# A change to a kernel

A Trainium2 kernel in Tile. Each change is traced through the code before it is run; then its result is given, and at the end why.

## The inputs

From the reference program:

~~~python
kernel_name = 'mk_decoder_postln_d2_seqx_r4_07ccd0'
~~~

The reference program's inputs, by name, type and shape:

~~~text
x: float32 [16, 128, 256]
ctx_1024: float32 [16, 128, 256]
mask_Bx1x1xS2_if1: int32 [16, 1, 1, 128]
L0_attn_c_attn_w: float32 [768, 256]
L0_attn_c_attn_b: float32 [768]
L0_attn_q2l_w: float32 [32, 16]
L0_attn_q2l_b: float32 [32]
L0_attn_kv2l_w: float32 [32, 16]
L0_attn_kv2l_b: float32 [32]
L0_attn_l2o_w: float32 [16, 32]
L0_attn_l2o_b: float32 [16]
L0_attn_wqk_w: float32 [32, 32]
L0_attn_wqk_b: float32 [32]
L0_attn_cproj_w: float32 [256, 256]
L0_attn_cproj_b: float32 [256]
L0_xattn_Wq: float32 [256, 256]
L0_xattn_bq: float32 [256]
L0_xattn_Wk: float32 [256, 256]
L0_xattn_bk: float32 [256]
L0_xattn_Wv: float32 [256, 256]
L0_xattn_bv: float32 [256]
L0_xattn_ln_gamma: float32 [256]
L0_xattn_ln_beta: float32 [256]
L0_ffn_w_gate: float32 [704, 256]
L0_ffn_w_up: float32 [704, 256]
L0_ffn_w_down: float32 [256, 704]
L1_attn_w_attn: float32 [512, 256]
L1_attn_b_attn: float32 [512]
L1_attn_w_k2: float32 [256, 256]
L1_attn_b_k2: float32 [256]
L1_attn_w_proj: float32 [256, 256]
L1_attn_b_proj: float32 [256]
L1_xattn_Wq: float32 [256, 256]
L1_xattn_bq: float32 [256]
L1_xattn_Wk: float32 [256, 256]
L1_xattn_bk: float32 [256]
L1_xattn_Wv: float32 [256, 256]
L1_xattn_bv: float32 [256]
L1_xattn_Wo: float32 [256, 256]
L1_xattn_bo: float32 [256]
L1_xattn_W1: float32 [256, 1024]
L1_xattn_b1: float32 [1024]
L1_xattn_W2: float32 [1024, 256]
L1_xattn_b2: float32 [256]
L1_xattn_g1: float32 [256]
L1_xattn_be1: float32 [256]
L1_xattn_g2: float32 [256]
L1_xattn_be2: float32 [256]
L1_ffn_weight: float32 [256, 256]
L1_ffn_bias: float32 [256]
~~~

## The kernel

This version passes the check below. Parts that the changes do not touch are left out, as marked.

~~~python
from contextlib import ExitStack
import concourse.bass as bass
import concourse.tile as tile
from concourse import mybir
from concourse._compat import with_exitstack
F32 = mybir.dt.float32
BF16 = mybir.dt.bfloat16
I32 = mybir.dt.int32
U32 = mybir.dt.uint32
AF = mybir.ActivationFunctionType
ALU = mybir.AluOpType
AX = mybir.AxisListType
B, T, D, H, HD, LAT = 16, 128, 256, 16, 16, 32
P = 128
NS = 6
W3 = 3 * 4
VW = HD + 1
FF = 704
NFC = 6
HID = 1024
EPS = 1e-5
COLS = [
    ("qkv", 6), ("x0q", 2), ("a1q", 4), ("a1k", 4), ("a1k2", 4), ("x1q", 4), ("x1k", 4), ("b1", 8),
# ... lines 24 to 30 left out
BIASES = [
    ("qkv", 0, 0, 512), ("x0q", 0, 128, 256), ("a1qk", 0, 256, 512), ("a1k2", 0, 384, 256), ("x1q", 2, 384, 256),
# ... lines 33 to 38 left out
    at, out = 0, {}
# ... lines 40 to 45 left out
ARRAYS = [
    ("xT", (P, 2, B * T)), ("x", (B, T, D)), ("ctxT", (P, 2, B * T)), ("mask", (1, B * T)),
# ... lines 48 to 51 left out
    ("w_x0q", (P, 2, D)), ("w_x0kv", (P, 2, 2 * D)),
# ... lines 53 to 58 left out
class Clock:
    def __init__(self):
        self.free = dict(PE=0.0, V=0.0, S=0.0, GP=0.0, Q=1.0)
# ... lines 62 to 67 stand in the diff
        return max((self.wrote.get(self.key(i), ("", 0.0))[1] + 0.06 for i in ins), default=0.0) - begin
    @staticmethod
    def key(ap):
        t = getattr(ap, "tensor", None)
        return getattr(t, "name", None) if t is not None else getattr(ap, "name", None)
    def run(self, eng, out, ins, cost, after=0.0):
        at = self.free[eng]
        k = self.key(out)
        for by, when in (self.wrote.get(k, (eng, 0.0)), self.read.get(k, (eng, 0.0))):
            at = max(at, when + 0.06 if by != eng else 0.0)
        for i in ins:
            by, when = self.wrote.get(self.key(i), (eng, 0.0))
            at = max(at, when + 0.06 if by != eng or eng == "GP" else 0.0)
        end = at + cost
        self.free[eng] = end
        for i in ins:
            self.read[self.key(i)] = max((eng, end), self.read.get(self.key(i), (eng, 0.0)), key=lambda t: t[1])
        self.wrote[k] = (eng, end + after)
        self.last = max(self.last, end + after)
# ... lines 87 to 92 stand in the diff
    n = 1
    for s in ap.shape[1:]:
        n *= s
    return n
class Timed:
    def __init__(self, clock, name, engine):
        self._c, self._n, self._e = clock, name, engine
        self.engine = engine.engine
        self.filler = None
    def fill(self, out, ins):
        bank = self._c.fresh.pop(Clock.key(out), None)
        if bank is None or self.filler is None:
# ... lines 105 to 107 left out
        for _ in range(int(0.7 * self._c.wait(out, ins) / cost)):
            self._c.run("PE", bank, (), cost, 0.17)
            self._e.matmul(bank, lhsT=lhsT, rhs=rhs, start=True, stop=True)
    def _cost(self, op, out, ins, silu=False):
# ... lines 112 to 126 left out
        if self._n == "S":
            cost = 0.175 + n * 0.00081 + 0.09 * columns
            if op == "activation":
                table = "silu" if silu else "exp"
# ... lines 131 to 134 left out
        if self._n == "V":
            if op == "reciprocal":
                return 0.16 + n * 0.0062, 0.0
            if any("ps" in str(Clock.key(i)) for i in ins) or op in ("tensor_reduce", "bn_stats"):
# ... lines 139 to 147 left out
    def __getattr__(self, op):
        f = getattr(self._e, op)
        def call(*args, **kw):
# ... lines 151 to 154 left out
            self._c.run(self._n, aps[0], aps[1:], cost, after)
# ... lines 156 to 158 left out
def decoder_kernel(ctx: ExitStack, tc: tile.TileContext, a: dict, out: bass.AP):
    nc = tc.nc
    clock = Clock()
    V, S, PE, GP = (
        Timed(clock, n, e) for n, e in (("V", nc.vector), ("S", nc.scalar), ("PE", nc.tensor), ("GP", nc.gpsimd))
    )
    const = ctx.enter_context(tc.tile_pool(name="const", bufs=1))
    own = ctx.enter_context(tc.tile_pool(name="own", bufs=1))
    wk = ctx.enter_context(tc.tile_pool(name="wk", bufs=2))
    sm = ctx.enter_context(tc.tile_pool(name="sm", bufs=4))
    ps_s = ctx.enter_context(tc.tile_pool(name="ps_s", bufs=1, space=bass.MemoryType.PSUM))
    ps_p = ctx.enter_context(tc.tile_pool(name="ps_p", bufs=4, space=bass.MemoryType.PSUM))
    turns = {}
    def turn(name, n):
# ... lines 173 to 183 stand in the diff
        return t
    def mine(s, tag, shape, name, dtype=F32):
        return ring(own, f"{tag}{s}", 1, shape, dtype, name)
    w = {}
    def load(name, queue, shape=None, src=None):
        w[name] = const.tile(list(shape or a[name].shape), F32, tag=name, name=name)
        queue.dma_start(out=w[name], in_=a[name] if src is None else src)
        clock.load(w[name], 4 * _cols(w[name]))
    def load_heads(name, at=0, n=H, queue=nc.sync):
        if name not in w:
            w[name] = const.tile([P, 2, a[name].shape[2] // 2], F32, tag=name, name=name)
        src = a[name][:, :, 32 * at : 32 * (at + n)].rearrange("p k (h d) -> p k h d", d=32)
        for kc in range(2):
            queue.dma_start(
                out=w[name][:, kc, HD * at : HD * (at + n)].rearrange("p (h d) -> p h d", d=HD),
                in_=src[:, kc, :, :HD],
            )
            clock.load(w[name], 4 * HD * n, True)
    incoming = {}
    def load_input(b):
        s = b % NS
        t = mine(s, f"x{turn(f'x{s}', 2)}_", [P, 2, P], f"xT_in_{b}")
        nc.sync.dma_start(out=t, in_=a["xT"][:, :, b * T : (b + 1) * T])
        if b < 3:
            clock.load(t, 8 * P)
        else:
            arrives(t)
        incoming[b] = t
    def arrives(t):
        clock.wrote[clock.key(t)] = ("Q", max(clock.free["PE"], clock.free["Q"]) + 2.5)
    def raw(pool, tag, shape, src, queue, **kw):
        t = pool.tile(list(shape), F32, tag=tag, name=f"raw_{tag}", **kw)
        queue.dma_start(out=t, in_=src)
        clock.load(t, 4 * _cols(t))
        return t
    ctx.enter_context(tc.manual_schedule(engines={PE.engine, V.engine, S.engine, GP.engine, nc.sync.engine}))
# ... lines 220 to 226 left out
    raw_v = raw(wk, "e", (P, 2, D), a["w_qkv"][:, :, 2 * D :], nc.scalar, bufs=4)
    brow = own.tile([P, NB - 896], F32, tag="A3", name="brow")
    GP.memset(brow, 0.0)
# ... lines 230 to 234 left out
    clock.load(brow, 4 * 512 * 12 // P, True)
    raw_l2o = raw(own, "C3", (P, 4 * VW), a["w_l2o"], nc.sync)
    load_input(1)
    raws = {"w_gate": [], "w_up": []}
    for name, at, tag, n in (
        ("w_gate", 0, "e", 2), ("w_gate", 2, "A", 2), ("w_gate", 4, "B", 2),
        ("w_up", 0, "C", 2), ("w_up", 2, "D", 2), ("w_up", 4, "t2", 2),
    ):
        src = a[name][:, at : at + n, :]
        if tag in ("e", "t2"):
            t = raw(wk, tag, (P, n, D), src, nc.sync, bufs=4 if tag == "e" else 3)
        else:
            t = raw(own, f"{tag}{NS - 1}", (P, n, D), src, nc.sync)
# ... lines 248 to 251 left out
    for name in ("w_x0kv", "w_x0q", "blk"):
# ... lines 253 to 258 left out
        at = ROW[name]
        return rows[:, at.start - NADD : at.stop - NADD]
    ident = const.tile([P, P], F32, tag="ident", name="ident")
    GP.memset(ident, 0.0)
    GP.affine_select(
        out=ident, in_=ident, compare_op=ALU.not_equal, fill=1.0, base=0, pattern=[[-1, P]], channel_multiplier=1
    )
    unit = const.tile([P, 32], F32, tag="unit", name="unit")
    V.tensor_reduce(unit, ident.rearrange("p (r i) -> p i r", i=32), AX.X, ALU.add)
# ... lines 268 to 278 left out
    for i, name in enumerate(starts):
        if i % 2 == 0:
            pair = own.tile([P, 2, P], F32, tag=("v", "y", "yT", "x0_", "x1_")[i // 2] + str(NS - 1), name="wide")
        wides[name] = pair[:, i % 2, :]
    def widen(name):
        at = starts[name]
        columns = cols[:, at : at + 8 : 2] if isinstance(name, tuple) else cols[:, at : at + 4]
        GP.tensor_copy(
# ... lines 287 to 290 left out
    GP.memset(ones3, 1.0)
    ident_b = const.tile([P, P], BF16, tag="ident_b", name="ident_b")
    GP.tensor_copy(ident_b, ident)
    wqk_b = const.tile([P, 1], F32, tag="wqk_b", name="wqk_b")
    GP.tensor_scalar(wqk_b, col("wqk"), LAT**-0.5, None, ALU.mult)
    causal = const.tile([P, 5, 64], BF16, tag="causal", name="causal")
    for i in range(0, 5, 2):
        n = min(2, 5 - i)
        cm = wk.tile([P, 2, 64], F32, tag="bd", name="cm", bufs=1)
        GP.memset(cm, 0.0)
        GP.affine_select(
# ... lines 302 to 304 left out
        GP.tensor_copy(causal[:, i : i + n, :], cm[:, :n, :])
    causal = causal.rearrange("p a b -> p (a b)")
    maxima = [const.tile([P, 4, 32], BF16, tag=f"maxima{i}", name=f"maxima{i}") for i in range(2)]
    for t in maxima:
        GP.memset(t, 0.0)
    spare = list(maxima)
    half = const.tile([P, 1], F32, tag="half", name="half")
    GP.memset(half, -0.5)
    pick = const.tile([P, 4], BF16, tag="pick", name="pick")
    pick_f = const.tile([P, 4], F32, tag="pick_f", name="pick_f")
    V.tensor_reduce(pick_f, unit[:, :W3].rearrange("p (i c) -> p c i", c=4), AX.X, ALU.add)
# ... lines 316 to 318 left out
    for i, term in ((1, -1753088.0), (2, -2560.0)):
        V.scalar_tensor_tensor(terms, unit[:, i : i + 1], term, terms, ALU.mult, ALU.add)
    parity, parity_half = (const.tile([P, 2], F32, tag=n, name=n) for n in ("parity", "parity_half"))
    for o in range(2):
        V.tensor_reduce(
            parity[:, o : o + 1], ident.rearrange("p (g o d) -> p o g d", o=2, d=HD)[:, o], AX.XY, ALU.add
        )
    dense = [const.tile([P, P], F32, tag=f"dense{o}", name=f"dense{o}") for o in range(2)]
    for o, t in enumerate(dense):
        GP.memset(t, 0.0)
        GP.tensor_copy(
            t[:, 64 * o : 64 * o + 64].rearrange("p (r d) -> p r d", d=HD),
            ident.rearrange("p (r d) -> p r d", d=32)[:, :, :HD],
# ... lines 332 to 335 left out
    GP.memset(strict, 1.0)
    GP.affine_select(
        out=strict, in_=strict, compare_op=ALU.is_gt, fill=0.0, base=0, pattern=[[1, P]], channel_multiplier=-1
    )
    GP.tensor_scalar(parity_half, parity, 0.5, None, ALU.mult)
    rows = const.tile([P, NROW - NADD], F32, tag="rows", name="rows")
    nc.gpsimd.dma_start(out=rows, in_=a["rows"][:, NADD:].partition_broadcast(P))
    clock.load(rows, 4 * (NROW - NADD))
    l2o = own.tile([P, H * VW], F32, tag="B3", name="l2o")
    nc.gpsimd.dma_start(out=l2o, in_=a["rows"][:, ROW["l2o"]].partition_broadcast(P))
    clock.load(l2o, 4 * H * VW)
    def psum(pool, tag, shape, name, dtype=F32):
        t = ring(pool, tag, 4, [P, 512], F32, "ps_" + name)
        clock.fresh[Clock.key(t)] = t[:, :]
# ... lines 350 to 358 left out
            v = v.rearrange("p (a b c) -> p a b c", b=shape[1], c=shape[2])
        return v
    def bank(shape, name, dtype=F32):
# ... lines 362 to 369 stand in the diff
            t = work("silu", 1, [P, n], "term", BF16)
            S.copy(t, left)
            to = dst if i == 1 else work("fC", 1, [P, n], "left")
            V.scalar_tensor_tensor(to, t, later[:, i : i + 1], left, ALU.mult, ALU.add)
            left = to
    bts = [
        (at, const.tile([P, n], BF16, tag=f"bt{at}", name=f"bt{at}"))
        for at, n in ((0, P), (P, 3 * P), (4 * P, 3 * P), (7 * P, NB - 7 * P))
    ]
    def bt(at, n):
        first, t = [i for i in bts if i[0] <= at][-1]
        return t[:, at - first : at - first + n]
    def bias_block(p, name, spread):
# ... lines 383 to 385 left out
        else:
            PE.matmul(p, lhsT=wides[name], rhs=ident, start=True, stop=True)
    def bias_blocks(*blocks):
        at, n = blocks[0][0], len(blocks)
        p = bank((n, P), f"bias_{at}")
        for i, (_, name, spread) in enumerate(blocks):
            bias_block(p[:, i, :], name, spread)
        t = work("t2", 3, [P, n * P], f"bias_{at}")
        S.copy(t, p)
        three_terms(bt(at, n * P), t, n * P)
    bias_blocks((0, "qkv", False))
    PE.filler = (ident_b, ones3.unsqueeze(1).to_broadcast([P, 4, P]))
    place = {name: (g, c, n) for name, g, c, n in BIASES}
    three_terms(bt(896, NB - 896), brow, NB - 896)
    g, c, n = place["a1p"]
    twice = bt(c, n)[32 * g : 32 * g + 32, :]
    GP.tensor_scalar(twice, twice, 2.0, None, ALU.mult)
    bl = const.tile([P, H * VW], BF16, tag="bl", name="bl")
    def bias_row(p, name, waits=()):
        PE.fill(p, waits)
        if name == "l2o":
            g, src = 0, bl
        else:
            g, c, n = place[name]
# ... lines 410 to 446 stand in the diff
        PE.matmul(p, lhsT=bt(c, P), rhs=sel[:, g : g + n // P, :], start=True, stop=False)
        for c in range(p.shape[1]):
            for kc in range(2):
                PE.matmul(
                    p[:, c, :], lhsT=weight[:, kc, c * P : (c + 1) * P], rhs=rhs[:, kc, :], start=False,
                    stop=(kc == 1 and c == p.shape[1] - 1),
                )
# ... lines 454 to 458 left out
    def by_groups(ss, lhsT, rhs, start, stop):
        for c in range(4):
            for r in range(4):
                PE.matmul(ss[:, r, c, :], lhsT=lhsT(r, c), rhs=rhs(r, c), start=start, stop=stop and c == 3)
    def quad(name):
        t = ring(ps_s, "s", 1, [P, 4, 512], F32, "ps_" + name)
        clock.fresh[Clock.key(t)] = t[:, 0, :]
        return t.rearrange("p r (c n) -> p r c n", n=P)
    def by_parity(dst, p):
        for o in range(2):
            S.activation(dst[:, 2 * o : 2 * o + 2, :], p, AF.Identity, scale=parity[:, o : o + 1])
    def attention(b, s, q, k, v, masked, name):
# ... lines 471 to 473 left out
        def begin(ss, transposed_):
            for g in range(4 if masked is None else 0):
                for r in range(4):
                    at = 96 + 32 * (r - g)
                    PE.matmul(
                        ss[rs[g], r, :, :], lhsT=ident_b[rs[r], rs[r]],
                        rhs=causal[rs[r], at : at + P].unsqueeze(1).to_broadcast([32, 4, P]), start=True, stop=False,
                    )
            for r in range(4):
                if masked is not None:
                    m = masked[32 * r : 32 * r + 3, :]
                    o = ones3[32 * r : 32 * r + 3, :]
                    PE.matmul(
                        ss[:, r], lhsT=m if transposed_ else o,
                        rhs=(o if transposed_ else m).unsqueeze(1).to_broadcast([3, 4, P]), start=True, stop=False,
                    )
        yield "PE", "quad", "mx", q, k
# ... lines 491 to 510 stand in the diff
        st = quad(f"st_{name}")
        if masked is not None:
            begin(st, True)
        w3 = [slice(32 * r, 32 * r + W3) for r in range(4)]
        PE.fill(st, [mT])
        for c in range(4):
            for r in range(4):
                PE.matmul(st[:, r, c, :], lhsT=k[rs[r], c, :], rhs=q[rs[r], c % nq, :], start=masked is None, stop=False)
            for r in range(4):
                PE.matmul(
# ... lines 521 to 537 stand in the diff
                h = 8 * (c % 2) + 2 * r + c // 2 if pairs else 8 * (r // 2) + 2 * c + r % 2
                PE.matmul(
                    yp[32 * c : 32 * c + 32, r if pairs else 2 * (r % 2) + r // 2, :], lhsT=v[:, h * VW : h * VW + 32], rhs=e[r][:, c, :],
# ... lines 541 to 552 stand in the diff
        y = mine(s, "y", [P, D], f"y_{name}")
        V.tensor_tensor(
            y.rearrange("p (b i d) -> p b i d" if pairs else "p (i b d) -> p b i d", b=2, d=HD), t[:, :, :, :HD],
            ri.to_broadcast([P, 2, 8, HD]), ALU.mult,
        )
        return y
    def with_bias(b, s, name, tag):
        t = mine(s, tag, [P, D], f"xb_{name}_{b}")
# ... lines 561 to 574 stand in the diff
    def to_grid(dst, src, n, size, top, least, magic, low, name):
# ... lines 576 to 606 stand in the diff
    def fp4(dst, src, width, name):
        yield from to_grid(dst, src, width // 16, 16, 6.0, 1e-12, 1.5 * 2.0**22, 1.0 - 2.0**-23, name)
    def fp6(dst, src, width, name):
        yield from to_grid(dst, src, width // 32, 32, 7.5, 1e-30, 1.5 * 2.0**20, None, name)
    wv = const.tile([P, 2, H * VW], F32, tag="wv", name="wv")
    def fold_values():
        yield "PE", "p"
        t = bank((4, P), "fold_t")
# ... lines 615 to 626 stand in the diff
        PE.matmul(p, lhsT=kT, rhs=raw_l2o, start=True, stop=True)
        m = own.tile([P, 8 * VW], F32, tag="A4", name="fold_md")
        GP.memset(m, 0.0)
        S.copy(m[:64, : 4 * VW], p[:64, :])
        S.copy(m[64:, 4 * VW :], p[64:, :])
        yield "PE", "p2"
        for kc in range(2):
            p = bank((H * VW,), f"fold_w{kc}")
            for oc in range(2):
                PE.matmul(
                    p[:, oc * 8 * VW : (oc + 1) * 8 * VW], lhsT=vT[:, 2 * kc + oc, :], rhs=m, start=True, stop=True
                )
            S.copy(wv[:, kc, :], p)
        p = bank((H * VW,), "fold_b")
        for oc in range(2):
            PE.matmul(
                p[:, oc * 8 * VW : (oc + 1) * 8 * VW], lhsT=col("qkv", 4 + oc).to_broadcast([P, P]), rhs=m,
                start=True, stop=False,
            )
            for i in range(2):
                at = (2 * oc + i) * 4 * VW
                PE.matmul(
                    p[:, at : at + 4 * VW], lhsT=col("kv2l").to_broadcast([P, P]), rhs=raw_l2o, start=False, stop=(i == 1)
                )
        V.tensor_tensor(l2o, p, l2o, ALU.add)
        three_terms(bl, l2o, H * VW)
        release("wv", [bl, wv])
    def later_biases():
        for blocks in (
            ((128, "x0q", False), (256, "a1q", True), (384, "a1k2", True)),
            ((512, "x1k", True), (640, "b1", False), (768, "b1b", False)),
        ):
            yield "PE", "p"
            bias_blocks(*blocks)
        release("bt", [t for _, t in bts])
    def values(s, name):
        v = mine(s, "v", [P, H * VW + HD], f"v_{name}")
        GP.memset(v[:, H * VW :], 0.0)
        return v
    def l0_attn(b, s):
        if b not in incoming:
            load_input(b)
        xT = incoming[b]
        xs[b] = new_x(b, s, "in")
        nc.sync.dma_start(out=xs[b], in_=a["x"][b])
        yield "PE", "p", xT
# ... lines 673 to 678 stand in the diff
        q = mine(s, "B", [P, 4, P], f"q0_{b}")
        k = mine(s, "C", [P, 4, P], f"k0_{b}")
        rot = mine(s, "D", [P, 4, P], f"rot_{b}")
        yield "PE", "quad", qk
        ps = quad(f"lat_{b}")
        PE.fill(ps, [qk])
        parts = [(x + y, x, y, 2 * j) for j, x in enumerate(("q2l", "kv2l")) for y in ("", "_p")]
        for i, (name, _, _, at) in enumerate(parts):
            for c in range(2):
                for r in range(4):
                    PE.matmul(
                        ps[64 * c : 64 * c + 64, r, i, :],
                        lhsT=w["w_" + name][32 * r : 32 * r + 32, 64 * (r % 2) : 64 * (r % 2) + 64],
# ... lines 692 to 708 stand in the diff
        yield "PE", "bt", y
        yT = yield from features(y, s, f"a0_{b}")
        h = yield from out_proj(yT, w["w_cproj"], "cproj", xs[b], s, f"a0_{b}")
        xs[b] = new_x(b, s, "a0")
        yield from layernorm(xs[b], h, f"a0_{b}")
    def context(b, s, name):
        t = mine(s, "ctx", [P, 2, P], f"ctx_{name}_{b}")
        nc.sync.dma_start(out=t, in_=a["ctxT"][:, :, b * T : (b + 1) * T])
        arrives(t)
        return t
    def l0_xattn(b, s, ctx_):
        yield "PE", "p", ctx_
# ... lines 721 to 745 stand in the diff
        z = mine(s, "C", [P, D], f"z_x0_{b}")
        yield from layernorm_affine(z, h, "x0g", xb, f"x0i_{b}")
        xs[b] = new_x(b, s, "x0")
        yield from layernorm(xs[b], z, f"x0_{b}")
    gu = const.tile([P, 2, 2, FF], F32, tag="gu", name="gu")
    down = const.tile([P, NFC, D], F32, tag="down", name="qw_down")
    wf = const.tile([P, 2, D], F32, tag="qw_f1", name="qw_f1")
    def quantised_weights():
        yield ("V",)
        downs = []
        for which, name in enumerate(("w_gate", "w_up")):
            for t, i, j in raws[name]:
                q = t[:, i : i + 2, :].rearrange("p j d -> p (j d)")
                yield from fp4(q, q, 2 * D, f"{name}_{j}")
                yield "PE", "p"
                p = bank((4, P), f"wt_{name}_{j}")
                for jj in range(2):
# ... lines 763 to 774 stand in the diff
                downs.append((which, at // P, n, q))
        for j, f0, n, q in downs:
            yield from fp4(q, q, n, f"down_{j}_{f0}")
            yield "PE", "p"
            t = bank((3, P), f"wt_down_{j}_{f0}")
# ... lines 780 to 800 stand in the diff
        yield from fp4(q, xs[b], D, f"x_{b}")
        qT = yield from features(q, s, f"xq_{b}")
        h = mine(s, "A", [P, FF], f"hh_{b}")
        w2 = FF // 2
        for j in range(2):
            cs = slice(j * w2, (j + 1) * w2)
            yield "PE", "p2", qT
            pg, pu = (bank((w2,), f"{n}_{b}_{j}") for n in ("pg", "pu"))
# ... lines 809 to 825 stand in the diff
        p = bank((D,), f"dn_{b}")
# ... lines 827 to 832 stand in the diff
        yield from layernorm(xs[b], r, f"f0_{b}")
    def l1_attn(b, s):
        xT = yield from features(xs[b], s, f"x1a_{b}")
        sc = HD**-0.5
        q = mine(s, "B", [P, 2, P], f"a1q_{b}")
        k = mine(s, "C", [P, 4, P], f"a1k_{b}")
        qa = mine(s, "A", [P, 2, P], f"a1qa_{b}")
        ka = mine(s, "D", [P, 4, P], f"a1ka_{b}")
# ... lines 841 to 853 stand in the diff
                ALU.mult, ALU.add,
            )
        v = values(s, f"a1_{b}")
        v3 = v[:, : H * VW].rearrange("p (h d) -> p h d", d=VW)
        GP.memset(v3[:, :, HD : HD + 1], 1.0)
        GP.tensor_copy(v3[:, :, :HD], xs[b].rearrange("p (h d) -> p h d", d=HD))
# ... lines 860 to 883 stand in the diff
        )
        m = [pair[r // 2][:, r % 2] for r in range(4)]
        yield "PE", "p", er, *pair
        p = bank((2, P), f"yt_{b}")
        PE.fill(p, m)
        for i in range(2):
            PE.matmul(p[:, i, :], lhsT=y[:, i * P : (i + 1) * P], rhs=ident, start=(i == 0), stop=False)
        for i in range(2):
            for o in range(2):
                for j in range(4):
                    PE.matmul(
                        p[32 * j : 32 * j + 32, i, :],
                        lhsT=er[: P - 1, 4 * i + j, 2 * o : 2 * o + 2, :].rearrange("p o d -> p (o d)"),
# ... lines 897 to 930 stand in the diff
        h = yield from out_proj(yT, w["w_x1o"], "x1o", xs[b], s, f"x1_{b}")
        t = mine(s, "C", [P, D], f"x1_{b}")
        yield from layernorm_affine(t, h, "g1", row("be1"), f"x1i_{b}")
        tT = yield from features(t, s, f"x1t_{b}")
# ... lines 935 to 943 stand in the diff
        p = bank((D,), f"ff2_{b}")
# ... lines 945 to 950 stand in the diff
        yield from layernorm_affine(z, h, "g2", xb, f"x1j_{b}")
        xs[b] = new_x(b, s, "x1")
        yield from layernorm(xs[b], z, f"x1_{b}")
    def l1_ffn(b, s):
        yield "V", xs[b]
        if b + NS < B:
            load_input(b + NS)
        q = mine(s, "y", [P, D], f"f1q_{b}")
        yield from fp6(q, xs[b], D, f"f1_{b}")
        qT = yield from features(q, s, f"f1_{b}")
        h = yield from out_proj(qT, wf, "f1", xs[b], s, f"f1_{b}")
        y = mine(s, "y", [P, D], f"out_{b}")
        yield from layernorm(y, h, f"f1_{b}")
        nc.sync.dma_start(out=out[b], in_=y)
    def stages(b, s):
        ctx_ = context(b, s, "")
        yield from l0_attn(b, s)
        yield from l0_xattn(b, s, ctx_)
        yield from l0_ffn(b, s)
        yield from l1_attn(b, s)
# ... lines 971 to 977 stand in the diff
        if name == "place":
            name = f"place{NS - 1}"
# ... lines 980 to 987 stand in the diff
            at = max([at] + (tiles or [self.ready]))
# ... lines 989 to 1011 stand in the diff
    for name in ("w_x1q", "w_x1k"):
# ... lines 1013 to 1026 stand in the diff
def _arrays(i):
    import numpy as np
    f = np.float32
# ... lines 1030 to 1058 left out
    x1q = heads32(X1["bq"]).reshape(4, P).T.copy()
    x1q[HD::32] = HD**0.5
    cols = {
# ... lines 1062 to 1065 left out
        "x0q": X0["bq"].reshape(2, P).T,
# ... lines 1067 to 1083 left out
    out = {
        "xT": split(i["x"].reshape(-1, D).T), "x": i["x"], "ctxT": split(i["ctx_1024"].reshape(-1, D).T),
        "mask": i["mask_Bx1x1xS2_if1"].reshape(1, -1),
        "cols": np.concatenate([cols[n] for n, _ in COLS], 1),
        "rows": np.concatenate([rows[n] for n, _ in ROWS])[None, :],
# ... lines 1089 to 1093 left out
        "w_x0q": split(X0["Wq"].T), "w_x0kv": split(np.concatenate([X0["Wk"], X0["Wv"]], 0).T),
# ... lines 1095 to 1122 left out
~~~

## The check

Each version is built for the chip and then run in the instruction-level simulator with its race detector on. The run must end, and the outputs must be finite and agree with the reference within bounds. A version can fail by a data race, a semaphore race, a deadlock, NaN or inf, wrong values, a read of memory that it has not written, or a refusal by the build. The simulator fills memory that was never written with NaN and refuses most reads of bytes that still belong to an earlier tile. Tile gives a tile its slot at its first write; tiles of one tag take their slots in the order in which the code first writes them, while other ready work may be reordered; a deadlock over slots is found when the kernel is built.

## Change 1, to the kernel above

~~~diff
--- before.py
+++ after.py
@@ -62,6 +62,7 @@
         self.wrote, self.read = {}, {}
         self.mode = self.table = None
         self.last = 0.0
+        self.kept = set()
         self.fresh = {}
     def wait(self, out, ins):
         begin = max(self.free["PE"], self.read.get(self.key(out), ("", 0.0))[1] + 0.06)
@@ -87,6 +88,8 @@
     def load(self, out, size, small=False):
         self.free["Q"] += size * P / (0.28e6 if not small else 0.1e6)
         self.wrote[self.key(out)] = ("Q", self.free["Q"] + 2.0)
+    def ends(self, ap):
+        return float("inf") if self.key(ap) in self.kept else self.done(ap)
     def done(self, ap):
         return max(t.get(self.key(ap), ("", 0.0))[1] for t in (self.wrote, self.read))
 def _cols(ap):
@@ -173,11 +176,16 @@
         turns[name] = turns.get(name, -1) + 1
         return turns[name] % n
     rings = {}
+    size = {}
+    opened = []
     def ring(pool, tag, bufs, shape, dtype, name):
         t = pool.tile(shape, dtype, tag=tag, name=name, bufs=bufs)
         held = rings.setdefault(tag, [])
+        size[tag] = bufs
+        opened.append(t)
+        clock.kept.add(clock.key(t))
         if len(held) >= bufs:
-            old = min(held, key=clock.done)
+            old = min(held, key=clock.ends)
             held.remove(old)
             clock.read[Clock.key(t)] = ("", clock.done(old))
         held.append(t)
@@ -362,8 +370,9 @@
         return psum(ps_p, "p", shape, name, dtype)
     def work(tag, bufs, shape, name, dtype=F32):
         return ring(wk, tag, bufs, shape, dtype, name)
-    def small(n, tag, name, bufs=4):
-        return ring(sm, tag, bufs, [P, n], F32, name)
+    now = []
+    def small(n, tag, name):
+        return ring(sm, f"{tag}{now[-1].s}", 1, [P, n], F32, name)
     def three_terms(dst, src, n):
         left = src
         for i in range(2):
@@ -410,37 +419,39 @@
             src = bt(c, n)
         PE.matmul(p, lhsT=sel[:, g, :], rhs=src, start=True, stop=False)
     def moments(h, name):
+        yield "V", h
         st = small(6, "bnst", f"st_{name}")
         V.bn_stats(st, h)
         mv = small(2, "bnmv", f"mv_{name}")
         V.bn_aggr(mv, st)
-        ve = small(1, "ve", f"ve_{name}")
-        GP.tensor_scalar(ve, mv[:, 1:2], EPS, None, ALU.add)
-        r = small(1, "rstd", f"rstd_{name}")
-        GP.tensor_tensor(r, ve, half, ALU.pow)
-        return mv[:, 0:1], r
+        yield "GP", mv
+        t = small(3, "rstd", f"rstd_{name}")
+        GP.tensor_scalar(t[:, 0:1], mv[:, 1:2], EPS, None, ALU.add)
+        r = t[:, 1:2]
+        GP.tensor_tensor(r, t[:, 0:1], half, ALU.pow)
+        return mv[:, 0:1], r, t[:, 2:3]
     def layernorm(dst, h, name):
-        m, r = moments(h, name)
-        mr = small(1, "mr_", f"mr_{name}")
+        m, r, mr = yield from moments(h, name)
         GP.tensor_scalar(mr, m, r, -1.0, ALU.mult, ALU.mult)
-        yield "S", mr
+        yield "S", mr, h
         S.activation(dst, h, AF.Identity, bias=mr, scale=r)
     def layernorm_affine(dst, h, g, shift, name):
-        m, r = moments(h, name)
+        m, r, _ = yield from moments(h, name)
+        yield "V", m
         V.scalar_tensor_tensor(h, h, m, row(g), ALU.subtract, ALU.mult)
-        yield "V", r, shift
+        yield "V", r, shift, h
         V.scalar_tensor_tensor(dst, h, r, shift, ALU.mult, ALU.add)
     xs = {}
     def new_x(b, s, name):
         k = turn(f"x{s}", 2)
         return mine(s, f"x{k}_", [P, D], f"x_{name}_{b}")
     def transposed(src, n_chunks, dst, name):
-        for c0 in range(0, n_chunks, 4):
-            n = min(4, n_chunks - c0)
-            t = bank((n, P), f"tr_{name}_{c0}")
-            for i in range(n):
-                PE.transpose(t[:, i, :], src[:, (c0 + i) * P : (c0 + i + 1) * P], ident)
-            S.copy(dst[:, c0 : c0 + n, :], t)
+        yield "PE", "p", src
+        t = bank((n_chunks, P), f"tr_{name}")
+        for i in range(n_chunks):
+            PE.transpose(t[:, i, :], src[:, i * P : (i + 1) * P], ident)
+        yield "S", t
+        S.copy(dst, t)
     def project(p, weight, rhs, bias):
         PE.fill(p, [rhs])
         g, c, n = place[bias]
@@ -491,20 +502,22 @@
         ss = quad(f"s_{name}")
         begin(ss, False)
         by_groups(ss, lambda r, c: q[rs[r], c % nq, :], lambda r, c: k[rs[r], c, :], False, True)
+        yield "V", ss
         nm = small(16, "nm", f"nm_{name}")
         V.tensor_reduce(nm, ss.rearrange("p r c n -> p (r c) n"), AX.X, ALU.max, negate=True)
         nm = nm.rearrange("p (r c) -> p r c", c=4)
         mx = spare.pop(0)
-        left = [small(16, "left", f"left{i}_{name}").rearrange("p (r c) -> p r c", c=4) for i in range(2)]
+        left = small(16, "left", f"left_{name}").rearrange("p (r c) -> p r c", c=4)
         V.tensor_copy(mx[:, :, 0:4], nm)
-        V.tensor_tensor(left[0], nm, mx[:, :, 0:4], ALU.subtract)
-        V.tensor_copy(mx[:, :, 4:8], left[0])
-        V.tensor_tensor(mx[:, :, 8:12], left[0], mx[:, :, 4:8], ALU.subtract)
+        V.tensor_tensor(left, nm, mx[:, :, 0:4], ALU.subtract)
+        V.tensor_copy(mx[:, :, 4:8], left)
+        V.tensor_tensor(mx[:, :, 8:12], left, mx[:, :, 4:8], ALU.subtract)
         yield "PE", "p", mx
         t = bank((P,), f"tm_{name}", BF16)
         PE.transpose(t, mx.rearrange("p r c -> p (r c)"), ident_b)
         release("mx", [mx])
         spare.append(mx)
+        yield "S", "mT", t
         mT = work("mT", 2, [P, P], f"mT_{name}", BF16)
         S.copy(mT, t)
         yield "PE", "quad", "e", mT
@@ -521,17 +534,18 @@
                     st[:, r, c, :], lhsT=pick[w3[r], c : c + 1].to_broadcast([W3, P]), rhs=mT[w3[r], :],
                     start=False, stop=masked is None or c == 3,
                 )
-        pair = []
+        pair = [work("e", 4, [P, 2, 4, P], f"e_{name}_{i}") for i in range(2)]
         for i in range(2):
-            pair.append(work("e", 4, [P, 2, 4, P], f"e_{name}_{i}"))
+            yield "S", st, *pair
             S.activation(pair[i], st[:, 2 * i : 2 * i + 2], AF.Exp)
             if masked is None:
+                yield "GP", pair[i], pair[1], *([st] if i == 0 else [])
                 GP.affine_select(
                     out=pair[i], in_=pair[i], compare_op=ALU.is_ge, fill=0.0, base=0, pattern=[[0, 8], [1, P]],
                     channel_multiplier=-1,
                 )
         e = [pair[r // 2][:, r % 2] for r in range(4)]
-        yield "PE", "p", pair[1], v
+        yield "PE", "p", *pair, v
         yp = bank((4, P), f"yp_{name}")
         for r in range(4):
             for c in range(4):
@@ -541,12 +555,14 @@
                     start=True, stop=True,
                 )
         release("e", pair)
+        yield "S", "t2", yp
         ys = work("t2", 3, [P, 4, P], f"ys_{name}")
         S.copy(ys, yp)
         yield "PE", "p", ys
         t = bank((4 * P,), f"ty_{name}")
         for c in range(4):
             PE.transpose(t[:, c * P : (c + 1) * P], ys[:, c, :], ident)
+        yield "V", t
         t = t.rearrange("p (i b d) -> p b i d" if pairs else "p (b i d) -> p b i d", b=2, d=32)
         ri = small(16, "ri", f"ri_{name}").rearrange("p (b i d) -> p b i d", b=2, d=1)
         V.reciprocal(ri, t[:, :, :, HD : HD + 1])
@@ -561,14 +577,14 @@
         GP.tensor_tensor(t, xs[b], row(name), ALU.add)
         return t
     def features(y, s, name):
-        yield "PE", "p", y
         yT = mine(s, "yT", [P, 2, P], f"yT_{name}")
-        transposed(y, 2, yT, name)
+        yield from transposed(y, 2, yT, name)
         return yT
     def out_proj(yT, weight, bias, residual, s, name):
         yield "PE", "p", yT
         p = bank((D,), f"op_{name}")
         product(p, yT, weight, bias)
+        yield "V", p
         h = mine(s, "yT", [P, D], f"h_{name}")
         V.tensor_tensor(h, p, residual, ALU.add)
         return h
@@ -576,31 +592,31 @@
         width = n * size
         lock = "fC" if width > D else "fc"
         yield "V", lock, src
+        st = work(lock, 1, [P, width], f"fc_{name}")
         s3 = src.rearrange("p (n s) -> p n s", s=size)
-        am, sc, rc = (small(n, k, f"{k}_{name}", 2) for k in ("am", "sc", "rc"))
+        am, sc, rc = (ring(sm, k + lock, 1, [P, n], F32, f"{k}_{name}") for k in ("am", "sc", "rc"))
         V.tensor_reduce(am, s3, AX.X, ALU.max, apply_absolute_value=True)
         V.tensor_scalar(sc, am, 1.0 / top, least, ALU.mult, ALU.max)
         V.reciprocal(rc, sc)
         if low is not None:
             V.tensor_scalar(rc, rc, low, None, ALU.mult)
+        yield "V", rc, sc, st
         xn = dst
         x3 = xn.rearrange("p (n s) -> p n s", s=size)
-        yield "V", rc
         V.tensor_tensor(x3, s3, rc.unsqueeze(2).to_broadcast([P, n, size]), ALU.mult)
-        yield "V", xn
-        st = work(lock, 1, [P, width], f"fc_{name}")
+        yield "V", xn, sc, st
         V.tensor_scalar(st.bitcast(U32), xn.bitcast(U32), 0x7F800000, None, ALU.bitwise_and)
         V.tensor_scalar(st, st, 1.0, magic, ALU.max, ALU.mult)
         if low is None:
+            yield "S", "silu", xn, st, sc
             ab = work("silu", 1, [P, width], f"ft_{name}")
             S.activation(ab, xn, AF.Abs)
+            yield "V", ab, st, sc
             V.scalar_tensor_tensor(xn, ab, -(2.0**-23), xn, ALU.mult, ALU.add)
-        yield "V", xn, st
+        yield "V", xn, st, sc
         V.tensor_tensor(xn, xn, st, ALU.add)
-        yield "V", xn
         V.tensor_tensor(xn, xn, st, ALU.subtract)
-        release(lock, [st])
-        yield "V", xn
+        yield "V", xn, sc
         V.tensor_tensor(
             dst.rearrange("p (n s) -> p n s", s=size), x3, sc.unsqueeze(2).to_broadcast([P, n, size]), ALU.mult
         )
@@ -615,12 +631,13 @@
         for kc in range(2):
             for oc in range(2):
                 PE.transpose(t[:, 2 * kc + oc, :], raw_v[:, kc, oc * P : (oc + 1) * P], ident)
+        yield "S", t
         vT = own.tile([P, 4, P], F32, tag="B4", name="fold_vT")
         S.copy(vT, t)
         yield "PE", "p"
         t = bank((P,), "fold_k")
         PE.transpose(t, w["w_kv2l"], ident)
-        kT = work("fc", 1, [P, P], "fold_kT")
+        kT = own.tile([P, P], F32, tag="D4", name="fold_kT")
         S.copy(kT, t)
         yield "PE", "p"
         p = bank((4 * VW,), "fold_m")
@@ -673,6 +690,7 @@
         p = bank((4, P), f"qk_{b}")
         project(p, w["w_qkv"], xT, "qkv")
         qk = mine(s, "A", [P, 4, P], f"qk_{b}")
+        yield "S", p
         S.copy(qk, p)
         cos = w["cosT"].unsqueeze(1).to_broadcast([P, 4, P])
         sin = w["sinT"].unsqueeze(1).to_broadcast([P, 4, P])
@@ -692,17 +710,21 @@
                         rhs=qk[32 * r : 32 * r + 32, at + c, :], start=True, stop=True,
                     )
         for j, dst in ((0, rot), (2, k)):
+            yield "V", "t22", ps
             ro = [work("t2", 3, [P, 4, P], f"rope{i}_{j}_{b}") for i in range(2)]
             for i, tab in enumerate((cos, sin)):
                 V.scalar_tensor_tensor(ro[i], ps[:, :, j + i, :], col(parts[j + i][0]), tab, ALU.add, ALU.mult)
+            yield "GP", *ro, *([ps] if j == 0 else [])
             GP.tensor_tensor(dst, ro[0], ro[1], ALU.add)
         yield "PE", "p", rot
         p = bank((4, P), f"qfk_{b}")
         PE.matmul(p, lhsT=w["w_wqk"], rhs=rot, start=True, stop=True)
+        yield "S", p
         S.activation(q, p, AF.Identity, bias=wqk_b, scale=LAT**-0.5)
         yield "PE", "p", "wv", xT
         p = bank((H * VW,), f"v0_{b}")
         product(p, xT, wv, "l2o")
+        yield "S", p
         v = values(s, f"a0_{b}")
         S.copy(v[:, : H * VW], p)
         y = yield from attention(b, s, q, k, v, None, f"a0_{b}")
@@ -721,25 +743,29 @@
         p = bank((2 * D,), f"x0kv_{b}")
         product(p, ctx_, w["w_x0kv"], "x0kv")
         kv = mine(s, "A", [P, 2 * D], f"kv_{b}")
+        yield "S", p
         S.copy(kv, p)
         xT = yield from features(xs[b], s, f"x0_{b}")
-        yield "PE", "p", kv, xT
+        yield "PE", "p2", kv, xT
         p2 = bank((2, P), f"x0m_{b}")
         for c in range(2):
             PE.matmul(
                 p2[:, c, :], lhsT=kv[:, c * P : (c + 1) * P], rhs=kv[:, D + c * P : D + (c + 1) * P],
                 start=True, stop=True,
             )
+        p = bank((2, P), f"x0q_{b}")
+        project(p, w["w_x0q"], xT, "x0q")
+        yield "S", p, p2
+        qT = mine(s, "B", [P, 2, P], f"x0q_{b}")
+        S.copy(qT, p)
+        yield "V", "bd", p2
         bd = work("bd", 1, [P, 2, P], f"bd_{b}")
         V.tensor_tensor(bd, p2, w["blk"].unsqueeze(1).to_broadcast([P, 2, P]), ALU.mult)
-        p = bank((2, P), f"x0q_{b}")
-        project(p, w["w_x0q"], xT, "x0q")
-        qT = mine(s, "B", [P, 2, P], f"x0q_{b}")
-        S.copy(qT, p)
         yield "PE", "p", bd, qT
         p3 = bank((2, P), f"x0a_{b}")
         for c in range(2):
             PE.matmul(p3[:, c, :], lhsT=qT[:, c, :], rhs=bd[:, c, :], start=True, stop=True)
+        yield "V", p3
         h = mine(s, "yT", [P, D], f"h_x0_{b}")
         V.tensor_tensor(h, p3.rearrange("p a b -> p (a b)"), xs[b], ALU.add)
         xb = with_bias(b, s, "x0b", "y")
@@ -763,12 +789,12 @@
                     for kc in range(2):
                         PE.transpose(p[:, 2 * kc + jj, :], q[:, jj * D + kc * P : jj * D + (kc + 1) * P], ident)
                 n = min(2 * P, FF - j * P)
+                yield "S", p
                 for kc in range(2):
                     S.copy(
                         gu[:, which, kc, j * P : j * P + n],
                         p[:, 2 * kc : 2 * kc + 2, :].rearrange("p j n -> p (j n)")[:, :n],
                     )
-                yield ("V",)
             for at, n in ((0, 384), (384, 320)):
                 q = mine(NS - 1, "ABCD"[len(downs)], [P, n], f"raw_down_{which}_{at}")
                 nc.sync.dma_start(out=q, in_=a["w_down"][:, which, at : at + n])
@@ -780,21 +806,22 @@
             for f in range(3):
                 m = min(P, n - f * P)
                 PE.transpose(t[:m, f, :], q[:, f * P : f * P + m], ident)
+            yield "S", t
             if f0 == 0:
                 S.copy(down[:, 0:3, j * P : (j + 1) * P], t)
             else:
                 S.copy(down[:, 3:5, j * P : (j + 1) * P], t[:, 0:2, :])
                 S.copy(down[:64, 5, j * P : (j + 1) * P], t[:64, 2, :])
-            yield ("V",)
         release("gu", [gu, down])
         release("place", [gu])
         for j in range(2):
+            yield "V", "t2"
             q = work("t2", 3, [P, D], f"raw_f1_{j}")
             nc.sync.dma_start(out=q, in_=a["w_f1"][:, j, :])
-            yield ("V",)
+            arrives(q)
+            yield "V", q
             yield from fp6(q, q, D, f"wf1_{j}")
-            yield "PE", "p"
-            transposed(q, 2, wf[:, :, j * P : (j + 1) * P], f"wf1_{j}")
+            yield from transposed(q, 2, wf[:, :, j * P : (j + 1) * P], f"wf1_{j}")
     def l0_ffn(b, s):
         yield "V", "gu", xs[b]
         q = mine(s, "y", [P, D], f"xq_{b}")
@@ -809,17 +836,20 @@
             for which, p in enumerate((pg, pu)):
                 for kc in range(2):
                     PE.matmul(p, lhsT=qT[:, kc, :], rhs=gu[:, which, kc, cs], start=(kc == 0), stop=(kc == 1))
+            yield "S", "silu", pg, pu
             si = work("silu", 1, [P, w2], f"silu_{b}_{j}")
             S.activation(si, pg, AF.Silu)
+            yield "V", si, pu
             V.tensor_tensor(h[:, cs], si, pu, ALU.mult)
         yield from fp4(h, h, FF, f"h_{b}")
-        yield "PE", "p2", h
         hT = [mine(s, "B", [P, 4, P], f"hT0_{b}"), mine(s, "C", [P, 2, P], f"hT1_{b}")]
-        transposed(h, 4, hT[0], f"hq_{b}")
+        yield from transposed(h, 4, hT[0], f"hq_{b}")
+        yield "PE", "p"
         t = bank((2, P), f"tr_hq_{b}_5")
         for f in (4, 5):
             n = min(P, FF - f * P)
             PE.transpose(t[:n, f - 4, :], h[:, f * P : f * P + n], ident)
+        yield "S", t
         S.copy(hT[1][:, 0, :], t[:, 0, :])
         S.copy(hT[1][:64, 1, :], t[:64, 1, :])
         yield "PE", "p", *hT
@@ -827,6 +857,7 @@
         for f in range(NFC):
             n = min(P, FF - f * P)
             PE.matmul(p, lhsT=hT[f // 4][:n, f % 4, :], rhs=down[:n, f, :], start=(f == 0), stop=(f == NFC - 1))
+        yield "V", p
         r = mine(s, "yT", [P, D], f"h_f0_{b}")
         V.tensor_tensor(r, p, xs[b], ALU.add)
         xs[b] = new_x(b, s, "f0")
@@ -841,13 +872,17 @@
         yield "PE", "p", xT
         p = bank((4, P), f"a1qk_{b}")
         project(p, w["w_a1qk"], xT, "a1qk")
+        yield "S", p
         S.activation(q, p[:, 0:2, :], AF.Identity, scale=sc)
+        by_parity(k, p[:, 2:4, :])
+        yield "V", q
         V.scalar_tensor_tensor(qa, q, 0.02, q, ALU.mult, ALU.min)
-        by_parity(k, p[:, 2:4, :])
         yield "PE", "p", xT
         p = bank((2, P), f"a1k2_{b}")
         project(p, w["w_a1k2"], xT, "a1k2")
+        yield "S", p
         S.activation(ka[:, 2:4, :], p, AF.Tanh, scale=sc * 0.01)
+        yield "GP", ka
         for o in range(2):
             GP.tensor_scalar(
                 ka[:, 2 * o : 2 * o + 2, :], ka[:, 2:4, :], parity_half[:, o : o + 1], parity_half[:, o : o + 1],
@@ -860,24 +895,28 @@
         ahead = mine(s, "yT", [P, D], f"ahead_{b}")
         nc.sync.dma_start(out=ahead[: P - 1, :], in_=xs[b][1:P, :])
         y = yield from attention(b, s, q, k, v, None, f"a1_{b}")
-        yield "PE", "quad", "e", ka, qa
+        yield "V", y
         er = mine(s, "C", [P, 8, 4, HD], f"er_{b}")
         GP.memset(er[:, :, 1:3, :], 0.0)
         V.tensor_tensor(
             er[: P - 1, :, 0:4:3, :], ahead[: P - 1, :].rearrange("p (n o d) -> p n o d", o=2, d=HD),
             y[: P - 1, :].rearrange("p (n o d) -> p n o d", o=2, d=HD), ALU.subtract,
         )
+        yield "PE", "quad", "e", ka, qa
         ss = quad(f"ma_{b}")
         rs = [slice(32 * r, 32 * r + 32) for r in range(4)]
         for c in range(4):
             for r in range(4):
                 PE.matmul(ss[:, r, c, :], lhsT=ka[rs[r], c, :], rhs=qa[rs[r], c % 2, :], start=True, stop=True)
         pair = [work("e", 4, [P, 2, 4, P], f"maT_{b}_{i}") for i in range(2)]
+        yield "V", ss, *pair
         V.tensor_tensor(
             pair[0].rearrange("p r c n -> p (r c) n"), ss[:, 0:2].rearrange("p r c n -> p (r c) n"),
             strict.unsqueeze(1).to_broadcast([P, 8, P]), ALU.mult,
         )
+        yield "S", ss, *pair
         S.copy(pair[1], ss[:, 2:4])
+        yield "GP", *pair
         GP.affine_select(
             out=pair[1], in_=pair[1], compare_op=ALU.is_gt, fill=0.0, base=0, pattern=[[0, 8], [1, P]],
             channel_multiplier=-1,
@@ -897,34 +936,42 @@
                         rhs=m[j][: P - 1, 2 * o + i, :], start=False, stop=(i == 1 and o == 1),
                     )
         release("e", pair)
+        yield "S", p
         yT = mine(s, "yT", [P, 2, P], f"yT_a1_{b}")
         S.copy(yT, p)
         h = yield from out_proj(yT, w["w_a1p"], "a1p", xs[b], s, f"a1_{b}")
         xs[b] = new_x(b, s, "a1")
         yield from layernorm(xs[b], h, f"a1_{b}")
     def l1_xattn(b, s, ctx_):
+        yield "V", "mi"
         mi = work("mi", 2, [P, P], f"mi_{b}", I32)
         nc.sync.dma_start(out=mi, in_=a["mask"][:, b * T : (b + 1) * T].partition_broadcast(P))
         q = mine(s, "B", [P, 2, P], f"x1q_{b}")
         k = mine(s, "C", [P, 4, P], f"x1k_{b}")
-        yield "PE", "p", ctx_
+        arrives(mi)
+        yield "V", "mb", mi
         mb = work("mb", 2, [P, P], f"mb_{b}")
         V.tensor_scalar(mb, mi, 0.0, None, ALU.not_equal)
         mr = mine(s, "mr", [P, P], f"mr_{b}", BF16)
         V.tensor_scalar(mr, mi, 0.0, terms, ALU.is_equal, ALU.mult)
+        yield "PE", "p", ctx_, mb
         p = bank((2, P), f"x1k_{b}")
         project(p, w["w_x1k"], ctx_, "x1k")
+        yield "S", p, mb
         by_parity(k, p)
+        yield "GP", k, mb
         GP.tensor_tensor(k, k, mb.unsqueeze(1).to_broadcast([P, 4, P]), ALU.mult)
         yield "PE", "p", ctx_
         p = bank((H * VW,), f"x1v_{b}")
         product(p, ctx_, w["w_x1v"], "x1v")
+        yield "S", p
         v = values(s, f"x1_{b}")
         S.copy(v[:, : H * VW], p)
         xT = yield from features(xs[b], s, f"x1_{b}")
         yield "PE", "p", xT
         p = bank((2, P), f"x1q_{b}")
         project(p, w["w_x1q"], xT, "x1q")
+        yield "S", p
         S.activation(q, p, AF.Identity, scale=HD**-0.5)
         y = yield from attention(b, s, q, k, v, mr, f"x1_{b}")
         yT = yield from features(y, s, f"x1y_{b}")
@@ -935,9 +982,10 @@
         ff = []
         for i in range(2):
             yield "PE", "p", tT
-            ff.append(mine(s, "AD"[i], [P, 4, P], f"ff{i}_{b}"))
             p = bank((4, P), f"ff_{b}_{i}")
             project(p, w["w_1"][:, :, 4 * i * P : 4 * (i + 1) * P], tT, f"b1_{i}")
+            yield "S", p
+            ff.append(mine(s, "AD"[i], [P, 4, P], f"ff{i}_{b}"))
             S.activation(ff[i], p, AF.Relu)
         xb = with_bias(b, s, "be2", "B")
         yield "PE", "p", *ff
@@ -945,6 +993,7 @@
         bias_row(p, "x1b2", ff)
         for c in range(8):
             PE.matmul(p, lhsT=ff[c // 4][:, c % 4, :], rhs=w["w_2"][:, c, :], start=False, stop=(c == 7))
+        yield "V", p
         h = mine(s, "yT", [P, D], f"h_ff_{b}")
         V.tensor_tensor(h, p, t, ALU.add)
         z = mine(s, "y", [P, D], f"z_x1_{b}")
@@ -971,7 +1020,9 @@
         yield from l1_xattn(b, s, ctx_)
         yield from l1_ffn(b, s)
         release(f"place{s}", [xs[b]])
-    free = {"fc": [0.0], "fC": [0.0], "e": [0.0, 0.0], "mx": [0.0, 0.0], "gu": [], "wv": [], "bt": []}
+    places = {"quad": ("s", 1), "p": ("p", 1), "p2": ("p", 2), "t2": ("t2", 1), "t22": ("t2", 2)}
+    places.update((tag, (tag, 1)) for tag in ("fc", "fC", "silu", "bd", "mT", "mi", "mb"))
+    free = {"e": [0.0, 0.0], "mx": [0.0, 0.0], "gu": [], "wv": [], "bt": []}
     for s in range(NS):
         free[f"place{s}"] = [0.0] if s < NS - 1 else []
     def release(name, tiles):
@@ -980,8 +1031,8 @@
         at = max(clock.done(t) for t in tiles)
         free[name].extend([at] * (B if name in ("gu", "wv", "bt") else 1))
     class Run:
-        def __init__(self, age, gen, need):
-            self.age, self.gen, self.need, self.ready = age, gen, need, 0.0
+        def __init__(self, age, s, gen, need):
+            self.age, self.s, self.gen, self.need, self.ready, self.held = age, s, gen, need, 0.0, []
         def start(self):
             at = clock.free[self.need[0]]
             tiles = [clock.wrote.get(clock.key(n), ("", 0.0))[1] + 0.06 for n in self.need[1:] if not isinstance(n, str)]
@@ -989,23 +1040,31 @@
             for n in self.need[1:]:
                 if not isinstance(n, str):
                     continue
-                if n == "quad" or n[0] == "p" and n in ("p", "p2"):
-                    held = sorted(clock.done(t) for t in rings.get("s" if n == "quad" else "p", []))
-                    k = 1 if n == "quad" else int(n[1:] or 1)
-                    if len(held) == (1 if n == "quad" else 4):
+                if n in places:
+                    tag, k = places[n]
+                    held = sorted(clock.ends(t) for t in rings.get(tag, []))
+                    if len(held) == size.get(tag):
                         at = max(at, held[k - 1])
                 elif not free[n]:
                     return None
                 else:
                     at = max(at, min(free[n]))
+            if at == float("inf"):
+                return None
             return at
         def step(self):
             for n in self.need[1:]:
                 if isinstance(n, str) and n in free:
                     free[n].remove(min(free[n]))
             clock.last = 0.0
+            now[:] = [self]
             self.need = next(self.gen, None)
             self.ready = clock.last
+            named = [clock.key(n) for n in (self.need or ())[1:] if not isinstance(n, str)]
+            was = self.held + opened
+            self.held = [t for t in was if clock.key(t) in named]
+            clock.kept.difference_update({clock.key(t) for t in was} - set(named))
+            opened.clear()
     for name, at in (("w_a1qk", 0), ("w_a1qk", H), ("w_a1k2", 0)):
         load_heads(name, at)
     load("w_a1p", nc.sync)
@@ -1013,14 +1072,19 @@
         load_heads(name)
     for name in ("w_x1v", "w_x1o", "w_1", "w_2"):
         load(name, nc.sync)
-    runs = [Run(-1, fold_values(), ("PE",)), Run(0.7, later_biases(), ("PE",)), Run(0.5, quantised_weights(), ("V",))]
+    runs = [
+        Run(-1, NS, fold_values(), ("PE",)), Run(0.7, NS, later_biases(), ("PE",)),
+        Run(0.5, NS, quantised_weights(), ("V",)),
+    ]
+    opened.clear()
+    clock.kept.clear()
     for b in range(B):
-        runs.append(Run(b, stages(b, b % NS), ("PE", f"place{b % NS}")))
+        runs.append(Run(b, b % NS, stages(b, b % NS), ("PE", f"place{b % NS}")))
     while runs:
         able = [(r.start(), r.age, r) for r in runs]
         able = [r for r in able if r[0] is not None]
         first = min(r[0] for r in able)
-        run = min((r for r in able if r[0] <= first + 0.35), key=lambda r: r[1])[2]
+        run = min((r for r in able if r[0] <= first), key=lambda r: (not r[2].held, round(r[2].ready / 3), r[1]))[2]
         run.step()
         if run.need is None:
             runs.remove(run)
~~~

### Trace

1. Hunks in order.
- `Clock`: `kept`, and `ends`, which returns infinity for a kept tile. `ring` records `size` and `opened`, and evicts by `clock.ends`.
- `small`: one slot per tag and run. `am`, `sc`, `rc` get a tag per lock, one slot each.
- `moments`, `layernorm`, `layernorm_affine`, `transposed`: split by yields. `ve`, `rstd`, `mr_` become three columns of one tile.
- `attention`: yields before each consumer, a place for `mT` and `t2`, one `left` tile, both `e` tiles opened together.
- `features`, `out_proj`, `to_grid`: `st` opened earlier, lock tokens dropped.
- Fold: `kT` moves from `fc` to `own` tag `D4`.
- Rope, cross attention (`p2`, `bd`), quantised weights, both FFNs, l1 attention, mask: yields naming tiles.
- Scheduler: `places` replaces the fc/fC tokens, `Run` gets `s` and `held`, and the choice is `r[0] <= first` with a new key.

2. Arithmetic of the norm. `t[:, 0:1]` gets var+EPS, `t[:, 1:2]` the power, `t[:, 2:3]` the product. `layernorm` writes `mr` from `m, r`, then `activation(bias=mr, scale=r)`: same formula. `layernorm_affine` ignores the third column, which nobody reads. No unwritten byte is read.

3. `left` as one tile. Trip: `left = nm - mx[0:4]`; `mx[4:8] = left`; `mx[8:12] = left - mx[4:8]`. No write to `left` comes after the first, so values are equal to those of the two-element list.

4. Space of `sm`. Before: five tags of 32 B x 4 = 640, three of 64 B x 4 = 768, and `am/sc/rc` at 44 x 4 = 176, padded to 192, x 2 x 3 = 1152; 2560 B. After: three tags x 6 x 32 = 576, three x 6 x 64 = 1152, `fc` 3 x 64 = 192, `fC` 3 x 192 = 576; 2496 B. `small` is never called by the run with `s = NS`. No growth. `kT` is 512 B in `D4`, a tag that already holds 2 KiB tiles.

5. One slot per run for `rstd0`-like tags: can a run need two at once? Each `moments` result is consumed before the same run calls `moments` again. `nm` and `left` are read before the `mx` yield; `ri` within one step. Closed.

6. The `kept` bookkeeping. After `step`, `held` is what the next yield names; anything else becomes evictable. A shared tile read later but not named could let another run's tile queue for its slot ahead of the read. Following each shared tag:
- attention: `ss` named by `"V", ss`; tm by `"S", "mT", t`; `mT` by the quad yield; `st` by `"S", st, *pair` and `"GP", pair[i], pair[1], *([st] if i == 0 ...)`. On i=1 `st` has no later reader. `yp`, `ys`, `ty` are each named.
- rope: `"V", "t22", ps`, then `"GP", *ro, *([ps] if j == 0 ...)`. `ps` survives to j=1.
- x0: `"S", p, p2`, then `"V", "bd", p2`, then `"PE", "p", bd, qT`. Fine.
- mask: `mi` to its last reader; `mb` through three yields to the GP multiply.
- FFN: `"S", "silu", pg, pu`, then `"V", si, pu`. Fine.
- `to_grid`: `st` and `sc` are named to their last reads; `rc` to the multiply; `am` is finished in its own step.

7. One gap: in `quantised_weights`, `q = work("t2", 3, ...)` is named by `"V", q` and by src, but `yield "V", rc, sc, st` omits it, so it becomes evictable while `fp6` still uses it. Does this make a cycle? Two such tiles exist, of three slots. A cycle needs a fourth live `t2` tile whose first write blocks an engine in front of every reader that could free a slot. The `ro` pair is opened only after a request for two of the three `t2` slots (`t22`), so one pair at most; with `q` and one `ys` that is four. The `ys` copy then waits for the GP add of the pair. That add needs only VectorE writes already issued, so a cycle needs some GP instruction between them that depends on ScalarE work behind the copy. That is possible on some orders, not forced.

8. Raw tiles bypass `ring`: the last `w_up` chunk sits in `t2` until quantised, so two slots are real where `size` says three. A `ro` pair against one live `ys` waits for that tile's transposes, which are PE work with inputs from ScalarE. Again a cycle needs an intervening PE instruction that depends on the blocked VectorE write; the order follows modelled start times, so such a PE instruction would normally start later. Not forced.

9. `later_biases` opens `silu` and `fC` in `three_terms` with only `"PE", "p"` asked. If it ran between the write of `st` and the subtract in a wide `to_grid`, the VectorE write of `left` would wait for accesses behind it. The window is now one yield (`"V", xn, st, sc`), where it was two. Early on, `later_biases` has ready 0 and needs only PE and a bank, while `quantised_weights` needs `src` loaded after `raw_v`. Its first block therefore tends to run first. The second block's place depends on the costs, whose lines are left out.

10. Slots held by setup tiles: `l2o` in `B3`, `raw_l2o` in `C3`, fold tiles in `A4`, `B4`, `D4`. Stages 3 and 4 write those tags only after `xT`, and `arrives` sets that at `max(PE, Q) + 2.5` after all loads have been counted, while fold waits only on earlier loads. New `kT` in `D4` fares as `vT` in `B4` does.

11. Can `able` become empty? Wanting while holding, among others: `ps` wants t22; `yp` wants t2; `ys` wants p; tm wants `mT`; `mT` wants quad and e. At most two `mT` owners exist because `mT` has two slots; filling four banks with tm as well as two `mT`, a quad and two `ys` needs more than six stages. `p2` holders waiting on `bd` while its holder wants p needs five stages at one point: unlikely. Silu holders want only V.

12. Legality of moved work. GP reads `mv`, `ka`, `ro`, `pair`, all SBUF; PSUM is read by V and S only, as the Trainium skill's PSUM page requires. The moved `by_parity` precedes the `qa` operation; both only read earlier results. Each `S.copy` from a bank follows its matmuls through tracked dependences.

13. Values: the `st` write, add and subtract keep their order; `qT` and `bd` swap harmlessly; `hT` is filled from the same `h`.

14. Weighing: no race or value change is found. What remains are slot cycles by coincidence (steps 7 to 9), and the changed choice of runs reshuffles everything. The riskiest access is `q` in `t2` across `fp6`; no line fully closes it, but each cycle needs a specific intervening instruction, and the naming closes nearly all other tiles. A pass is forecast, with a deadlock as the main alternative.

Verdict before the run: it passes the check (chance of passing: 62 in 100).

### Result

The version deadlocked.

~~~text
DeadlockException: Deadlock detected!
Tile left_421 (needed by I-422, InstTensorScalarPtr from kernel.py::159) is waiting for a slot of tag 'fC' of pool 'wk' (bufs=1); all of that tag's slots are held by fc_w_gate_0_338.
Tile ps_lat_1_461 (needed by I-462, InstMatmult from kernel.py::159) is waiting for a slot of tag 's' of pool 'ps_s' (bufs=1); all of that tag's slots are held by ps_lat_0_366.
Tile raw_down_0_0_785 (needed by I-786, InstDMACopy from kernel.py::800) is waiting for a slot of tag 'A5' of pool 'own' (bufs=1); all of that tag's slots are held by raw_A5_111.
If the tiles on a line above must be live at the same time, raise bufs= for their tag or give some of them another tag.
  line 1183, in kernel: with _tile.TileContext(nc) as tc:
~~~

## Trying a fix

Step 9 found it: `left_421` is the `fC` tile of `three_terms`, opened by `later_biases` while `fc_w_gate_0_338` still awaited its add and subtract behind it on VectorE; the `s` and `A5` lines follow. The fold has the same unasked opening, and step 7's `q` goes unnamed.

~~~diff
--- before.py
+++ after.py
@@ -601,5 +601,5 @@
         if low is not None:
             V.tensor_scalar(rc, rc, low, None, ALU.mult)
-        yield "V", rc, sc, st
+        yield "V", rc, sc, st, src
         xn = dst
         x3 = xn.rearrange("p (n s) -> p n s", s=size)
@@ -612,5 +612,5 @@
             ab = work("silu", 1, [P, width], f"ft_{name}")
             S.activation(ab, xn, AF.Abs)
-            yield "V", ab, st, sc
+            yield "V", ab, st, sc, xn
             V.scalar_tensor_tensor(xn, ab, -(2.0**-23), xn, ALU.mult, ALU.add)
         yield "V", xn, st, sc
@@ -647,5 +647,5 @@
         S.copy(m[:64, : 4 * VW], p[:64, :])
         S.copy(m[64:, 4 * VW :], p[64:, :])
-        yield "PE", "p2"
+        yield "PE", "p2", "silu", "fC"
         for kc in range(2):
             p = bank((H * VW,), f"fold_w{kc}")
@@ -674,5 +674,5 @@
             ((512, "x1k", True), (640, "b1", False), (768, "b1b", False)),
         ):
-            yield "PE", "p"
+            yield "PE", "p", "t2", "silu", "fC"
             bias_blocks(*blocks)
         release("bt", [t for _, t in bts])
~~~

Both bias users now start only when no run keeps `fC` or `silu`, and finish with those tiles inside one step. Holders of either tag ask only for an engine or, with `fc`, for `silu`, so the waits form no cycle. No space is added. The order of runs changes, and the raw tile that `t2` does not count remains a possible second deadlock. Chance of passing: 73 in 100.

The patched version deadlocked.

~~~text
DeadlockException: Deadlock detected!
Tile sc_x_1_1855 (needed by I-1858, InstTensorScalarPtr from kernel.py::159) is waiting for a slot of tag 'scfc' of pool 'sm' (bufs=1); all of that tag's slots are held by sc_x_0_1788.
If the tiles on a line above must be live at the same time, raise bufs= for their tag or give some of them another tag.
  line 1183, in kernel: with _tile.TileContext(nc) as tc:
~~~

### A second try, on top of the first

The first fault is gone and another shows: no `fC` wait is left. In `to_grid`, `sc` takes tag `scfc`, one slot for all runs, and only the lock tile `st` guards it. The last yield names `xn, sc` but not `st`, so `fc` counts as free while `sc` still has its closing multiply to come. The other run then opens its set: `sc_x_1_1855` wants the slot of `sc_x_0_1788`, whose multiply is not yet issued and would stand behind that write on VectorE. Keeping a name in `kept` does not guard `scfc`, as `places` lists `fc` and `fC` but not `scfc`. The change set this off by giving these tags one slot and letting the lock end before the multiply. A repair can hold `st` through that last step; naming it there serves both locks.

~~~diff
--- before.py
+++ after.py
@@ -617,5 +617,5 @@
         V.tensor_tensor(xn, xn, st, ALU.add)
         V.tensor_tensor(xn, xn, st, ALU.subtract)
-        yield "V", xn, sc
+        yield "V", xn, sc, st
         V.tensor_tensor(
             dst.rearrange("p (n s) -> p n s", s=size), x3, sc.unsqueeze(2).to_broadcast([P, n, size]), ALU.mult
~~~

No run can now open `am`, `sc` or `rc` of a lock until the previous holder has issued its closing multiply. That holder waits for VectorE alone, so no cycle is added, and neither space nor values change. The failing pair had got past the `gu` wait, so both quantised matrices were already behind it. The last `w_f1` pieces, the mask stages and a shifted order of runs remain untested. Chance of passing: 80 in 100.

The patched version passed the check.

The passing run bears out the last patch, untried on a chip. The `t2`, `silu`, `src` and `xn` additions went untested alone. Naming `later_biases` was a guess resting on left-out costs: `fold_values` opens `left` too. Try two's "letting the lock end" was no novelty: `release(lock, [st])` already preceded that multiply. Its "both quantised matrices" undercounts: `w_gate`, `w_up` and `w_down` are all quantised before `gu` is released. The last `w_up` chunk still sits in `t2` uncounted.

## Why change 1 failed

The message and the check's description give the rule: a one-slot tag passes on only after every access of its holder, those later in the code included. `start` guards only tags that the yield asks for; the slack and ages of the old choice likely protected `fC` before.

The second fault's rule: a tile of a tag that several runs share, and that no request in `places` or token in `free` covers, is guarded only while its lock tile is kept. The old `bufs` of 2 gave room there.

On a chip. The build stops while the instructions are being ordered, so no program exists and nothing reaches a chip.

The trace in hindsight. Step 9 had the place and dismissed it. It assumed "Its first block therefore tends to run first" and took comfort in a window of one yield, without weighing the changed choice of run. The slack `r[0] <= first + 0.35` with lowest age became `r[0] <= first`. `start` adds 0.06 to the write time of `st`, so the run holding `st` starts after V is free, and the preference for `held` counts only among runs tied for earliest. The old slack and ages (0.5 against 0.7) likely protected the passing kernel against `later_biases`; for `fold_values`, age -1, no printed line settles it.

Step 9 also missed `three_terms(bl, l2o, H * VW)` in `fold_values`. Step 6 claimed to follow each shared tag but tracked tiles named after opening, not requests before opening. It accepted `sc` because it is named to its last read, although naming guards nothing for a tag that `places` lacks; what counts is how long `st` is named.

Step 14 called the cycles coincidence, though step 9's needs only one interleaving. It also ranked `q` in `t2` as the riskiest access, while neither message names a `t2` tile. Step 7's gap is closed in the patched version, but no run shows that it was ever a fault.

To carry over. When a hand scheduler's slot requests or its choice of run change, list every call that opens a tag which several runs share, helpers included, and check that the yield before it asks for as many slots as the step has live at once, or that a lock covers the tag. Where a run keeps such a tile across a yield and the tag has no slot to spare, an opener with neither is protected only by the modelled timing that orders the runs. Where one lock stands for several tiles, keep its tile named until the step that issues the last access to any of them.
